# A change to a kernel

A Trainium2 kernel in raw Bass. Each change is traced through the code before it is run; then its result is given, and at the end why.

## The inputs

The reference program's inputs, by name, type and shape:

~~~text
L0_attn_hidden_states: float32 [32, 256, 128]
L0_attn_Wq: float32 [128, 128]
L0_attn_bq: float32 [128]
L0_attn_Wk: float32 [128, 128]
L0_attn_bk: float32 [128]
L0_attn_Wv: float32 [128, 128]
L0_attn_bv: float32 [128]
L0_attn_rel_bias: float32 [32, 16]
L0_ffn_w_up: float32 [512, 128]
L0_ffn_w_down: float32 [128, 512]
L1_attn_w_attn: float32 [128, 384]
L1_attn_b_attn: float32 [384]
L1_attn_w_proj: float32 [128, 128]
L1_attn_b_proj: float32 [128]
L1_ffn_Wr: float32 [128, 8]
L1_ffn_W1: float32 [8, 128, 512]
L1_ffn_b1: float32 [8, 512]
L1_ffn_W2: float32 [8, 512, 128]
L1_ffn_b2: float32 [8, 128]
L2_attn_W_in: float32 [512, 128]
L2_attn_conv_w: float32 [256, 1, 4]
L2_attn_conv_b: float32 [256]
L2_attn_W_x: float32 [96, 256]
L2_attn_W_dt: float32 [256, 64]
L2_attn_b_dt: float32 [256]
L2_attn_log_A: float32 [256, 16]
L2_attn_D_param: float32 [256]
L2_attn_W_out: float32 [128, 256]
L2_attn_ln_w: float32 [128]
L2_attn_ln_b: float32 [128]
L2_ffn_router_weight: float32 [32, 128]
L2_ffn_e_score_bias: float32 [32]
L2_ffn_gate_up_proj: float32 [32, 128, 128]
L2_ffn_down_proj: float32 [32, 128, 64]
L2_ffn_shared_gate_w: float32 [128, 128]
L2_ffn_shared_up_w: float32 [128, 128]
L2_ffn_shared_down_w: float32 [128, 128]
L3_attn_Wz: float32 [128, 128]
L3_attn_bz: float32 [128]
L3_attn_Wh: float32 [128, 128]
L3_attn_bh: float32 [128]
L3_attn_swish_beta: float32 []
L3_attn_ln_gamma: float32 [128]
L3_attn_ln_beta: float32 [128]
L3_ffn_U1: float32 [128, 32]
L3_ffn_V1: float32 [32, 512]
L3_ffn_b1: float32 [512]
L3_ffn_U2: float32 [512, 32]
L3_ffn_V2: float32 [32, 128]
L3_ffn_b2: float32 [128]
~~~

## The kernel

This version passes the check below. Parts that the changes do not touch are left out, as marked.

~~~python
import math
from contextlib import ExitStack
import numpy as np
import concourse.bass as bass
from concourse import mybir
F32 = mybir.dt.float32
BF16 = mybir.dt.bfloat16
HOST_BF16 = mybir.dt.np(BF16)
ALU = mybir.AluOpType
ACT = mybir.ActivationFunctionType
AX = mybir.AxisListType
P = 128
B, S, D = 32, 256, 128
# ... lines 14 to 17 left out
def wait(eng, sem, value):
    if not isinstance(value, int) or value > 0:
        eng.wait_ge(sem, value)
# ... lines 21 to 105 left out
def attention(nc, res, name, w, causal, held):
# ... lines 107 to 110 left out
    BAND = 160
    FIRST = 8
    K0Q, K1Q = S, (P if causal else S)
    with ExitStack() as ctx:
# ... lines 115 to 137 left out
        SA = [sc.ps(f"SA{i}", [P, 2 * S]) for i in range(2)]
# ... lines 139 to 174 left out
        else:
# ... lines 176 to 179 left out
            bias = BiasSetup(nc, sc, w, bmax, bexp, BAND, [Sx[0], Sx[1], SA[0]], probs)
        def pair(bank, wd):
            return bank[:, 0:2 * wd].rearrange("p (u q) -> p u q", u=2)
        with nc.Block() as block:
            @block.sync
            def _(sp):
# ... lines 186 to 188 left out
                def constants(k, sem):
# ... lines 190 to 193 left out
                    sp.wait_ge(bias.crows_stored, NPART * 16)
                    sp.dma_start(Qp[k][CROW:CROW + 6], bias.crows).then_inc(sem, 16)
# ... lines 196 to 206 left out
                def step(b, k, a, x_, m, c, p):
# ... lines 208 to 231 left out
                    if not causal and b == -3:
                        bias.store(sp)
# ... lines 234 to 291 left out
            def _(act):
                if not causal:
                    bias.load(act)
# ... lines 295 to 298 left out
                    bias.copy_lines(act)
# ... lines 300 to 317 left out
                def split(bb):
# ... lines 319 to 321 left out
                    nc.scalar.activation(qk32[:, 0:S], TURN[:, 0:S], ACT.Identity, bias=bqs[:], scale=scale)\
                        .then_inc(s["qk_ev"], 1)
                    nc.scalar.activation(qk32[:, S:2 * S], TURN[:, S:2 * S], ACT.Identity, bias=bqk[:, 1:2])\
# ... lines 325 to 332 left out
                def step(b, k, a, x_, m, c, p):
                    for j in range(8):
                        if c:
# ... lines 336 to 338 left out
                            nc.scalar.activation(probs[:, at:at + 2, 0:K0Q], pair(SA[j % 2], K0Q), ACT.Exp)\
                                .then_inc(s["ea_done"], 1)
                            wait(act, s["sb_mm"], 8 * b + j + 1)
                            nc.scalar.activation(probs[:, at:at + 2, K0Q:K0Q + K1Q], pair(SB, K1Q), ACT.Exp)\
# ... lines 343 to 363 left out
                    if not causal and b == -2:
# ... lines 365 to 367 left out
                        bias.place(act)
                run_steps(act, step)
            @block.vector
            def _(v):
# ... lines 372 to 449 left out
                def step(b, k, a, x_, m, c, p):
# ... lines 451 to 458 left out
                    if not causal and b == -3:
                        bias.split(v)
# ... lines 461 to 520 left out
            def _(pe):
                if not causal:
                    bias.look_up(pe)
# ... lines 524 to 589 left out
                uses = {"T": (3, "xt_ready", 1), "K": (3, "qk_ev", 2), "Y": (-1, "yt_ev", 1),
                        "M": (1, "mrow_ready", 1), "V": (3, "v_ready", 2), "R": (-1, "pr_done", 1)}
                order = [u for u in uses if causal or u not in "YR"]
                def claim(use, b):
                    at = order.index(use)
                    for n, u in enumerate(order):
                        off, sem, times = uses[u]
                        done = b + off + (1 if n < at else 0)
                        wait(pe, s[sem], times * max(0, min(done, B)) + (1 if u == "R" else 0))
                def step(b, k, a, x_, m, c, p):
# ... lines 600 to 605 left out
                    for j in range(8):
# ... lines 607 to 612 left out
                        if m and j == LATE + 1:
                            wait(pe, s["mp_ready"], b + 2)
                            claim("M", b)
# ... lines 616 to 620 left out
                        if causal and p and j == 4:
                            wait(pe, s["cseq"], 3 * 4 * b)
                            claim("Y", b)
# ... lines 624 to 626 left out
                        if causal and p and j == 7:
                            wait(pe, s["yt_ev"], b)
                            wait(pe, s["bplaced"], NPART * 16)
                            claim("R", b)
# ... lines 631 to 636 left out
                        if b == -2 and j == LATE:
                            pe.wait_ge(s["consts"], (BUF if causal else 6) * 16)
                            if not causal:
                                pe.wait_ge(bias.placed, 16)
# ... lines 641 to 646 left out
                        if not causal and b == -1 and j == LATE:
                            pe.wait_ge(s["thr_ready"], 2)
                            pe.wait_ge(bias.band_placed, NPART * 16)
# ... lines 650 to 661 left out
                        if a and j == 5:
                            claim("V", b)
# ... lines 664 to 671 left out
                        if a and j == 0:
                            wait(pe, s["xn_ready"], 2 * bb + 2)
                            claim("T", b)
# ... lines 675 to 677 left out
                        if a and j == 1:
                            wait(pe, s["xt_ready"], bb + 1)
                            claim("K", b)
# ... lines 681 to 695 left out
        self.NPART, self.N = NPART, N = 3, 512
# ... lines 697 to 711 left out
        NPART, N, lparts = self.NPART, self.N, self.lparts
# ... lines 713 to 718 left out
        N = self.N
# ... lines 720 to 731 left out
        N, line = self.N, self.line
# ... lines 733 to 736 left out
        N, line, lrest, lparts, seq = self.N, self.line, self.lrest, self.lparts, self.seq
# ... lines 738 to 778 left out
def ternary_ffn(nc, res, name):
    x, ident = res["x"], res["ident"]
    C = 4
    norm_factors(nc, res, name + "n", then="rms")
    with ExitStack() as ctx:
# ... lines 784 to 793 left out
        U = [sc.ps(f"U{i}", [P, GT]) for i in range(3)]
# ... lines 795 to 842 left out
        def _(act):
            def step(g, k, on):
# ... lines 845 to 848 left out
                if on(1):
                    wait(act, sq_done, C * g)
                    wait(act, down_mm, g)
                    for c in range(C):
                        n = C * (g + 1) + c
                        wait(act, up_mm, n + 1)
                        nc.scalar.activation(hT[(k + 1) % 2][:, c], U[(C * (k + 1) + c) % 2][:],
# ... lines 856 to 858 left out
        def _(pe):
            def step(g, k, on):
# ... lines 861 to 866 left out
                if on(1):
                    wait(pe, xt_ready, g + 2)
                    for c in range(C):
                        n = C * (g + 1) + c
                        wait(pe, gelu, n - 1)
                        nc.tensor.matmul(U[(C * (k + 1) + c) % 2][:], wu[:, c], xnT[(k + 1) % 2][:],
# ... lines 873 to 891 left out
    def load(sp, only=None):
# ... lines 893 to 903 left out
def routed_weights(nc, res, w):
    return held_weights(nc, res, "routed", {"wr": [P, 32], "bias": [P, G, 32], "fresh": [P, G, 32],
                                            "wg": [P, 17, P], "wu": [P, 17, P],
                                            "wd": [P, 17, P]}, w)
def state_weights(nc, res, w):
    half, vec = [P, 2, P], [P, 2]
    return held_weights(nc, res, "state", {"win": [P, 4, P], "cw": [P, 4, 2 * P], "la": [P, 2, 16], "cbias": vec,
                                           "bdt": vec, "dpar": vec, "lnw": [P, 1], "lnb": [P, 1], "wdl": half,
                                           "wbc": half, "wdt": half, "wout": half, "sel": ([P, 32, P], BF16)}, w)
def lowrank_ffn(nc, res, name, out):
    x, ident = res["x"], res["ident"]
    C, R = 4, 32
# ... lines 916 to 918 left out
    with ExitStack() as ctx:
# ... lines 920 to 925 left out
        U = [sc.ps(f"U{c}", [P, GT]) for c in range(C)]
# ... lines 927 to 965 left out
        def _(act):
            act.wait_ge(loaded, LOADS)
            def step(g, k, on):
# ... lines 969 to 972 left out
                if on(1):
                    wait(act, up_mm, g + 2)
                    wait(act, q_mm, g)
                    for c in range(C):
                        nc.scalar.activation(hT[(k + 1) % 2][:, c], U[c][:], ACT.Gelu_apprx_tanh,
                                             bias=b1[:, c:c + 1]).then_inc(gelu, 1)
            straight(act, step, GROUPS, 3)
        @block.tensor
        def _(pe):
            pe.wait_ge(loaded, LOADS)
            def step(g, k, on):
                if on(1):
                    wait(pe, p_ready, g + 2)
                    wait(pe, gelu, C * (g + 1))
                    for c in range(C):
                        r = slice(R * c, R * c + R)
                        last = nc.tensor.matmul(U[c][:], v1[r, :], pT[r, :], start=True, stop=True)
# ... lines 990 to 1013 left out
def min_gru(nc, res, name, load_next):
# ... lines 1015 to 1017 left out
    with ExitStack() as ctx:
# ... lines 1019 to 1024 left out
        keep, gate = ([sc.sb(f"{n}{i}", [P, GT]) for i in range(2)] for n in ("keep", "gate"))
# ... lines 1026 to 1041 left out
        def _(act):
            act.wait_ge(nb, 3)
            def step(g, k, on):
# ... lines 1045 to 1051 left out
                if on(2):
                    wait(act, z_mm, g + 3)
                    wait(act, y_ready, g + 1)
                    nc.scalar.activation(keep[k][:], Z[k][:], ACT.Sigmoid, bias=nbz[:], scale=-1.0).then_inc(gates, 1)
                    nc.scalar.activation(gate[k][:], Z[k][:], ACT.Sigmoid, bias=bz[:]).then_inc(gates, 1)
                if on(0):
                    wait(act, nmr_ready, g + 1)
                    wait(act, yg_ready, 2 * g - 1)
                    for t in range(G):
                        nc.scalar.activation(yn[:, t], Y[k][:, t], ACT.Identity, bias=nmr[:, t:t + 1],
                                             scale=root[:, t:t + 1]).then_inc(yn_ready, 1)
                if on(3):
                    b = g + 3
                    wait(act, xn_used, b - 1)
                    for t in range(G):
                        at = b * G + t
                        nc.scalar.activation(xn[b % 2][:, t], x[:, at], ACT.Identity, bias=shift[:, at:at + 1],
# ... lines 1069 to 1087 left out
        def _(v):
# ... lines 1089 to 1094 left out
            def step(g, k, on):
                if on(1):
# ... lines 1097 to 1100 left out
                    nc.vector.scalar_tensor_tensor(out=new[:], in0=HH[j][:], scalar=bh[:], in1=gate[j][:],
# ... lines 1102 to 1150 left out
def expert_choice(nc, res, name, w, load_next):
    x, ident = res["x"], res["ident"]
    E, C = 8, 4
    N = TILES * P
# ... lines 1155 to 1164 left out
    with ExitStack() as outer:
# ... lines 1166 to 1183 left out
        with ExitStack() as ctx:
# ... lines 1185 to 1199 left out
            U = [sc.ps(f"U{i}", [P, GT]) for i in range(2)]
# ... lines 1201 to 1306 left out
            def _(act):
# ... lines 1308 to 1311 left out
                def gelus(n):
                    e = n // QUARTERS
                    wait(act, down_mm, n - 1)
                    for c in range(C):
                        act.wait_ge(up_mm, n * C + c + 1)
                        nc.scalar.activation(hT[n % 2][:, c], U[c % 2][:], ACT.Gelu,
                                             bias=b1[:, e, c:c + 1]).then_inc(gelu, 1)
# ... lines 1319 to 1324 left out
            def _(pe):
# ... lines 1326 to 1340 left out
                def up(n):
                    e = n // QUARTERS
                    pe.wait_ge(xt_ready, n + 1)
                    for c in range(C):
                        wait(pe, gelu, n * C + c - 1)
                        nc.tensor.matmul(U[c % 2][:], w1[:, e, c * P:c * P + P], xnT[n % 2][:],
# ... lines 1347 to 1377 left out
def router_scores(nc, res, so, name, w, wts, E, loads, late_loads, keep):
    x, ident = res["x"], res["ident"]
    with ExitStack() as ctx:
# ... lines 1381 to 1403 left out
        def _(act):
# ... lines 1405 to 1411 left out
            nc.scalar.activation(wts[:], wts[:], ACT.Exp).then_inc(exped, 1)
# ... lines 1413 to 1458 left out
        same, before, tcol, loaded = held
# ... lines 1460 to 1559 left out
    before = same & (r[:, None] < r[None, :])
# ... lines 1561 to 1563 left out
def routed_experts(nc, res, name, load_next):
# ... lines 1565 to 1568 left out
    with ExitStack() as ctx:
        sc = Scope(nc, ctx, name)
        held, loaded, LOADS = res["routed"]
        wr, bias, fresh, wg, wu, wd = (held[n] for n in "wr bias fresh wg wu wd".split())
# ... lines 1573 to 1620 left out
        def _(v):
# ... lines 1622 to 1639 left out
            def router_b(b):
# ... lines 1641 to 1644 left out
                then(b, nc.vector.tensor_tensor(cor[:], e[:], bias[:], ALU.add))
# ... lines 1646 to 1702 left out
        def _(act):
# ... lines 1704 to 1707 left out
            def exps(b):
                wait(act, s["exp_in"], b + 1)
                nc.scalar.activation(e[:], e[:], ACT.Exp).then_inc(s["exped"], 1)
# ... lines 1711 to 1714 left out
            def silus(g, j, q):
# ... lines 1716 to 1718 left out
                nc.scalar.activation(sg[k][:], GB[k][:], ACT.Silu).then_inc(s["silu"], 1)
# ... lines 1720 to 1759 left out
                nc.tensor.matmul(GB[k][:], wg[:, q], xnT[j][:], start=True, stop=True).then_inc(s["g_mm"], 1)
                wait(pe, s["mul_done"], n - 1)
                nc.tensor.matmul(UB[k][:], wu[:, q], xnT[j][:], start=True, stop=True).then_inc(s["u_mm"], 1)
            turn(0)
            logits(0, 0)
            turn_weights(0)
            up(0, 0, 0)
            def step(g, j, q, more, nxt):
                n, k = g * NQ + q, (j + q) % 2
                if more:
                    if q == 1:
                        turn(g + 1)
                    if q == 3:
                        logits(g + 1, 1 - j)
                    if q == 11:
                        turn_weights(g + 1)
                if nxt:
                    up(*nxt)
                if q == 0:
                    wait(pe, s["added"], g - 1)
                    nc.tensor.matmul(OUT[j][:].rearrange("p t d -> p (t d)"), zero[:, 0:P], zero[:], start=True, stop=False)
                wait(pe, s["mul_done"], n + 1)
                for t in range(G):
                    last = nc.tensor.matmul(OUT[j][:, t], hm[k][:, t * P:t * P + P], wd[:, q], start=False,
                                            stop=(q == NQ - 1 and t == G - 1))
                last.then_inc(s["down_mm"], 1)
            by_group(pe, step, GROUPS, NQ)
def routed_constants():
    fresh = np.ones((P, G, 32), np.float32)
    fresh[:, :, 0] = 0.0
    return {"fresh": fresh}
def state_space(nc, res, name, load_next):
    x, ident = res["x"], res["ident"]
    NB, N, CH = GT // S, 16, 2
    with ExitStack() as ctx:
        sc = Scope(nc, ctx, name)
        held, loaded, LOADS = res["state"]
        win, wk, wdl, wbc, wdt, wout = (held[n] for n in "win cw wdl wbc wdt wout".split())
        cbias, bdt, dpar, lnw, lnb, la, sel = (held[n] for n in "cbias bdt dpar lnw lnb la sel".split())
        A = sc.sb("A", [P, CH, N])
        shift, grow, lower = (sc.sb(n, [P, TILES]) for n in ("shift", "grow", "lower"))
        tmp, dif, var = (sc.sb(n, [P, TILES]) for n in ("tmp", "dif", "var"))
        PADW = S + 3
        xn = sc.sb("xn", [P, G, D])
        xnp = sc.sb("xnp", [P, NB, PADW])
        u = [sc.sb(f"u{i}", [P, CH, GT]) for i in range(2)]
        sz = [sc.sb(f"sz{i}", [P, CH, GT]) for i in range(2)]
        dtA = [sc.sb(f"dtA{i}", [P, CH, GT]) for i in range(2)]
        dtu = [sc.sb(f"dtu{i}", [P, CH, GT]) for i in range(2)]
        et, least = sc.sb("et", [P, CH, GT]), sc.sb("least", [P, 1])
        dtl, bf, br = sc.sb("dtl", [P, GT]), sc.sb("bf", [P, GT]), sc.sb("br", [P, GT])
        bc = [sc.sb(f"bc{i}", [P, GT], BF16) for i in range(2)]
        Q = 4
        inp = [sc.sb(f"inp{i}", [P, CH, GT]) for i in range(Q)]
        Bs = [sc.sb(f"Bs{i}", [P, GT]) for i in range(Q)]
# ... lines 1815 to 1821 stand in the diff
        Y = [sc.ps(f"Y{c}", [P, GT]) for c in range(CH)]
        CC = sc.ps("CC", [P, GT])
        M = sc.ps("M", [P, GT])
        brows = nc.dram_tensor(name + "_brows", [2, 2 * N, GT], F32, kind="Internal").ap()
        names = ("set_up seta part var_ready root_ready factored xn_ready f_mm m_read u_ready sz_ready pseq rest_copied bc_ready capped ln_done dt_done dtu_done "
# ... lines 1827 to 1834 stand in the diff
        def by_vector(m):
            return m // N * (N - len(MOVED)) + sum(n not in MOVED for n in range(m % N + 1))
        def by_pool(m):
            return m // N * len(MOVED) + sum(n in MOVED for n in range(m % N + 1))
        def wait_product(eng, m):
            if m >= 0 and m % N in MOVED:
                wait(eng, s["mulC_pool"], by_pool(m))
            elif m >= 0:
                wait(eng, s["mulC"], by_vector(m))
        @block.sync
        def _(sp):
            def step(g, k, on):
# ... lines 1847 to 1854 stand in the diff
                            wait(sp, s["b_out"], 16 * (g + 2))
                        kk, nn = (k, n + 3) if n < N - 3 else ((k + 1) % 2, n + 3 - N)
                        wait(sp, s["mulB"], g * N + (n + 3) + 1 - Q)
                        sp.dma_start(Bs[nn % Q][:], bass.AP(brows.tensor, (kk * 2 * N + nn) * GT, [[0, P], [1, GT]]))\
                            .then_inc(b_in[nn % Q], 16)
                    if on(1) and n == N - 2:
                        wait(sp, s["mulC_pool"], len(MOVED) * (g + 1))
                        for i, nn in enumerate(MOVED):
                            sp.dma_start(Cs[i][:], bass.AP(brows.tensor, ((k + 1) % 2 * 2 * N + N + nn) * GT,
                                                           [[0, P], [1, GT]])).then_inc(s["c_in"], 16)
            straight(sp, step, GROUPS, 1, back=1)
# ... lines 1866 to 1880 stand in the diff
                wait(pool, b_in[n % Q], 16 * (m // Q + 1))
                wait(pool, s["dtu_done"], m // N + 1)
                wait(pool, s["scanned"], m + 1 - Q)
                nc.gpsimd.tensor_tensor(inp[n % Q][:], dtu[k][:], Bs[n % Q][:].unsqueeze(1).to_broadcast([P, CH, GT]),
                                        ALU.mult).then_inc(s["mulB"], 1)
            def cap(b):
                wait(pool, s["m_read"], U * b + ET_AT)
                nc.gpsimd.tensor_scalar(et[:], et[:], CAP, 0.0, ALU.min, ALU.max).then_inc(s["capped"], 1)
            def mulC(m, n):
                wait(pool, s["c_in"], 16 * len(MOVED) * (m // N + 1))
                wait(pool, s["scanned"], m + 1)
                wait(pool, s["y_mm"], CH * (m + 1 - Q))
                C = Cs[MOVED.index(n)][:].unsqueeze(1).to_broadcast([P, CH, GT])
                nc.gpsimd.tensor_tensor(hc[n % Q][:], h[n % 2][:], C, ALU.mult).then_inc(s["mulC_pool"], 1)
            def steps(b, j):
                wait(pool, s["dt_done"], b + 1)
                nc.gpsimd.tensor_tensor(dtu[j][:], dtA[j][:], u[j][:], ALU.mult).then_inc(s["dtu_done"], 1)
                wait(pool, s["dtu_done"], b + 1)
                nc.gpsimd.memset(dtA[j][:].rearrange("p c (b s) -> p (c b) s", b=NB)[:, :, 0:1], 1e25)\
                    .then_inc(s["dt_ready"], 1)
            def step(g, k, on):
                for n in range(N):
                    if n < N - 2 and on(0):
# ... lines 1904 to 1917 stand in the diff
        @block.scalar
        def _(act):
            act.wait_ge(loaded, LOADS)
            nc.scalar.activation(A[:], la[:], ACT.Exp).then_inc(s["seta"], 1)
            def root(i, lo, hi):
                wait(act, s["var_ready"], i)
                nc.scalar.activation(tmp[:, lo:hi], var[:, lo:hi], ACT.Sqrt).then_inc(s["root_ready"], 1)
            def first():
                root(1, 0, G)
                root(2, 0, G)
                wait(act, s["factored"], 3)
                for t in range(G):
                    nc.scalar.activation(xn[:, t], x[:, t], ACT.Identity, bias=shift[:, t:t + 1],
                                         scale=res["rstd2"][:, t:t + 1]).then_inc(s["xn_ready"], 1)
                wait(act, s["f_mm"], 1)
                wait(act, s["set_up"], 1)
                nc.scalar.activation(xnp[:, :, 3:PADW], M[:].rearrange("p (b s) -> p b s", b=NB), ACT.Identity,
                                     bias=lnb[:], scale=lnw[:]).then_inc(s["m_read"], 1)
                root(3, G, TILES)
                wait(act, s["f_mm"], 2)
                nc.scalar.activation(u[0][:, 0], Y[0][:], ACT.Identity, bias=cbias[:, 0:1]).then_inc(s["m_read"], 1)
                root(4, G, TILES)
                wait(act, s["f_mm"], 3)
                nc.scalar.activation(u[0][:, 1], Y[1][:], ACT.Identity, bias=cbias[:, 1:2]).then_inc(s["m_read"], 1)
                wait(act, s["m_read"], 3)
                nc.scalar.activation(u[0][:], u[0][:], ACT.Silu).then_inc(s["u_ready"], 1)
                wait(act, s["f_mm"], 4)
                nc.scalar.activation(dtl[:], CC[:], ACT.Copy).then_inc(s["m_read"], 1)
                for c, bank in ((0, M), (1, Y[0])):
                    wait(act, s["f_mm"], 5 + c)
                    nc.scalar.activation(et[:, c], bank[:], ACT.Exp, bias=bdt[:, c:c + 1]).then_inc(s["m_read"], 1)
                wait(act, s["f_mm"], 7)
                nc.scalar.activation(bf[:], Y[1][:], ACT.Copy)
                nc.scalar.activation(bc[0][:], Y[1][:], ACT.Copy).then_inc(s["m_read"], 1)
                wait(act, s["capped"], 1)
                nc.scalar.activation(et[:], et[:], ACT.Ln, bias=1.0).then_inc(s["ln_done"], 1)
                wait(act, s["ln_done"], 1)
                nc.scalar.activation(dtA[0][:], et[:], ACT.Identity, bias=least[:]).then_inc(s["dt_done"], 1)
                wait(act, s["pseq"], 0 + 1)
                nc.scalar.activation(bc[0][64:P], br[64:P], ACT.Copy).then_inc(s["rest_copied"], 1)
# ... lines 1958 to 1966 stand in the diff
                    wait(act, s["f_mm"], U * (b - 1) + 1)
                    if b == 1:
                        wait(act, s["factored"], 6)
                    for t in range(G):
                        at = b * G + t
                        nc.scalar.activation(xn[:, t], x[:, at], ACT.Identity, bias=shift[:, at:at + 1],
                                             scale=res["rstd2"][:, at:at + 1]).then_inc(s["xn_ready"], 1)
                if n == 1:
                    wait(act, s["f_mm"], U * b + 1)
                    nc.scalar.activation(xnp[:, :, 3:PADW], M[:].rearrange("p (b s) -> p b s", b=NB), ACT.Identity,
                                         bias=lnb[:], scale=lnw[:]).then_inc(s["m_read"], 1)
                if n in (3, 5):
                    c = (n - 3) // 2
                    wait(act, s["y_read"], CH * g)
                    wait(act, s["f_mm"], U * b + 2 + c)
                    nc.scalar.activation(u[j][:, c], M[:], ACT.Identity, bias=cbias[:, c:c + 1]).then_inc(s["m_read"], 1)
                if n == 6:
                    wait(act, s["m_read"], U * b + 3)
                    nc.scalar.activation(u[j][:], u[j][:], ACT.Silu).then_inc(s["u_ready"], 1)
# ... lines 1986 to 2003 stand in the diff
                    wait(act, s["scanned"], N * (b - 1))
                    nc.scalar.activation(dtA[j][:], et[:], ACT.Identity, bias=least[:]).then_inc(s["dt_done"], 1)
                if n in (11, 12):
                    c = n - 11
# ... lines 2008 to 2019 stand in the diff
                    nc.scalar.activation(x[:, at], x[:, at], ACT.Identity, bias=lower[:, at:at + 1],
                                         scale=grow[:, at:at + 1]).then_inc(s["grown"], 1)
            def decay(m, n, k):
                wait(act, s["scanned"], m - 1)
                if m == 1:
                    wait(act, s["m_read"], U)
                for c in range(CH):
                    nc.scalar.activation(dA[m % 2][:, c], dtA[k][:, c], ACT.Exp, scale=A[:, c, n:n + 1])\
                        .then_inc(s["dA_done"], 1)
            def step(g, k, on):
                if g < 0:
                    first()
                for n in range(N):
                    if n < N - 2 and on(0):
                        decay(g * N + (n + 2), n + 2, k)
                    if n >= N - 2 and on(1):
                        if n == N - 2:
                            wait(act, s["dt_ready"], g + 2)
# ... lines 2038 to 2045 stand in the diff
        @block.vector
        def _(v):
            stats, mean, rstd, rstd2 = res["stats"], res["mean"], res["rstd"], res["rstd2"]
            nc.vector.memset(least[:], DT_MIN)
            nc.vector.memset(xnp[:], 0.0).then_inc(s["set_up"], 1)
            v.wait_ge(loaded, LOADS)
            for c in range(CH):
                nc.vector.tensor_scalar(diag[:, c], ident[:], dpar[:, c:c + 1], None, ALU.mult)
            for c in range(CH):
                for t in range(4):
                    last = nc.vector.tensor_tensor(wk[:, t, c * P:c * P + P], win[:, c], wk[:, t, c * P:c * P + P], ALU.mult)
            last.then_inc(s["set_up"], 1)
            v.wait_ge(s["seta"], 1)
            nc.vector.tensor_scalar(A[:], A[:], -1.0, None, ALU.mult).then_inc(s["set_up"], 1)
            done = [0]
            def then(ins):
                done[0] += 1
                ins.then_inc(s["part"], 1)
                v.wait_ge(s["part"], done[0])
            def factors(i, lo, hi):
                r = slice(lo, hi)
                me, ce, mo, co = (stats[:, r, j] for j in (1, 2, 4, 5))
                nc.vector.tensor_tensor(tmp[:, r], me, mo, ALU.add)
                nc.vector.tensor_tensor(dif[:, r], me, mo, ALU.subtract)
                then(nc.vector.tensor_tensor(var[:, r], ce, co, ALU.add))
                nc.vector.tensor_scalar(mean[:, r], tmp[:, r], 0.5, None, ALU.mult)
                then(nc.vector.scalar_tensor_tensor(out=dif[:, r], in0=dif[:, r], scalar=0.25, in1=dif[:, r],
                                                    op0=ALU.mult, op1=ALU.mult))
                then(nc.vector.scalar_tensor_tensor(out=dif[:, r], in0=var[:, r], scalar=1.0 / D, in1=dif[:, r],
                                                    op0=ALU.mult, op1=ALU.add))
                nc.vector.tensor_scalar(var[:, r], dif[:, r], EPS, None, ALU.add).then_inc(s["var_ready"], 1)
                v.wait_ge(s["root_ready"], 2 * i + 1)
                then(nc.vector.reciprocal(rstd[:, r], tmp[:, r]))
                then(nc.vector.tensor_tensor(var[:, r], rstd[:, r], rstd[:, r], ALU.mult))
                then(nc.vector.tensor_tensor(dif[:, r], dif[:, r], var[:, r], ALU.mult))
                nc.vector.tensor_scalar(var[:, r], dif[:, r], EPS, None, ALU.add).then_inc(s["var_ready"], 1)
                nc.vector.scalar_tensor_tensor(out=lower[:, r], in0=mean[:, r], scalar=-1.0, in1=rstd[:, r],
                                               op0=ALU.mult, op1=ALU.mult).then_inc(s["factored"], 1)
                nc.vector.tensor_scalar(grow[:, r], rstd[:, r], 1.0, None, ALU.add).then_inc(s["factored"], 1)
                v.wait_ge(s["root_ready"], 2 * i + 2)
                then(nc.vector.reciprocal(dif[:, r], tmp[:, r]))
                then(nc.vector.tensor_tensor(rstd2[:, r], dif[:, r], rstd[:, r], ALU.mult))
                nc.vector.scalar_tensor_tensor(out=shift[:, r], in0=mean[:, r], scalar=-1.0, in1=rstd2[:, r],
                                               op0=ALU.mult, op1=ALU.mult).then_inc(s["factored"], 1)
            for part, (lo, hi, back) in enumerate(res["back"]):
                v.wait_ge(back, 16)
                for t in range(lo, hi):
                    last = nc.vector.bn_stats(stats[:, t, :], x[:, t, :])
                then(last)
                if part == 0:
# ... lines 2096 to 2102 stand in the diff
                nc.vector.tensor_tensor(dtu[0][:], dtA[0][:], u[0][:], ALU.mult).then_inc(s["dtu_done"], 1)
                wait(v, s["dtu_done"], 1)
                nc.vector.memset(dtA[0][:].rearrange("p c (b s) -> p (c b) s", b=NB)[:, :, 0:1], 1e25)\
                    .then_inc(s["dt_ready"], 1)
            def finish(g, k, n):
                xs = x[:, g * G:g * G + G, :]
                if n == 0:
                    wait(v, s["y_mm"], (g + 1) * N * CH)
                    wait(v, s["out_mm"], g)
                    wait(v, s["sz_ready"], g + 1)
                    for c in range(CH):
                        nc.vector.tensor_tensor(yy[:, c], Y[c][:], sz[k][:, c], ALU.mult).then_inc(s["y_read"], 1)
                if n == N:
                    wait(v, s["out_mm"], g + 1)
                    wait(v, s["grown"], G * (g + 1))
                    nc.vector.tensor_tensor(xs, xs, M[:].rearrange("p (t d) -> p t d", t=G), ALU.add)\
                        .then_inc(s["summed"], 1)
                    wait(v, s["summed"], g + 1)
                    row_stats(nc, res, g)
            def step(g, k, on):
                if on(0):
                    wait(v, s["dt_ready"], g + 1)
                for n in range(N):
                    m = g * N + n
                    if on(0):
                        wait(v, s["mulB"], m + 1)
                        wait(v, s["dA_done"], CH * (m + 1))
                        wait_product(v, m - 2)
                        nc.vector.tensor_tensor_scan(h[n % 2][:].rearrange("p c q -> p (c q)"),
                                                     dA[m % 2][:].rearrange("p c q -> p (c q)"),
                                                     inp[n % Q][:].rearrange("p c q -> p (c q)"), 0.0,
                                                     ALU.mult, ALU.add).then_inc(s["scanned"], 1)
                    if on(-2) and n == 0:
                        finish(g - 2, k, N)
                    if on(-1):
                        finish(g - 1, (k + 1) % 2, n)
                    if on(0) and n not in MOVED:
                        wait(v, s["cc_mm"], by_vector(m))
                        wait(v, s["scanned"], m + 1)
                        wait(v, s["y_mm"], CH * (m + 1 - Q))
                        nc.vector.tensor_tensor(hc[n % Q][:], h[n % 2][:], CC[:].unsqueeze(1).to_broadcast([P, CH, GT]),
                                                ALU.mult).then_inc(s["mulC"], 1)
            first()
            straight(v, step, GROUPS, 0, back=1)
            finish(GROUPS - 1, (GROUPS - 1) % 2, N)
        @block.tensor
        def _(pe):
            pe.wait_ge(loaded, LOADS)
            def first():
                wait(pe, s["xn_ready"], G)
                for t in range(G):
                    last = nc.tensor.transpose(M[:, t * P:t * P + P], xn[:, t], ident[:])
                last.then_inc(s["f_mm"], 1)
                wait(pe, s["set_up"], 2)
                wait(pe, s["m_read"], 1)
                for c in range(CH):
                    for t in range(4):
                        last = nc.tensor.matmul(Y[c][:].rearrange("p (b s) -> p b s", b=NB), wk[:, t, c * P:c * P + P],
                                                xnp[:, :, t:t + S], start=(t == 0), stop=(t == 3))
                    last.then_inc(s["f_mm"], 1)
                wait(pe, s["u_ready"], 1)
                for c in range(CH):
                    last = nc.tensor.matmul(CC[:], wdl[:, c], u[0][:, c], start=(c == 0), stop=(c == CH - 1))
                last.then_inc(s["f_mm"], 1)
                wait(pe, s["m_read"], 4)
                for c, bank in ((0, M), (1, Y[0])):
                    nc.tensor.matmul(bank[:], wdt[:, c], dtl[:], start=True, stop=True).then_inc(s["f_mm"], 1)
                for c in range(CH):
                    last = nc.tensor.matmul(Y[1][:], wbc[:, c], u[0][:, c], start=(c == 0), stop=(c == CH - 1))
                last.then_inc(s["f_mm"], 1)
                wait(pe, s["m_read"], 5)
                for c, bank in ((0, M[:]), (1, dA[1][:, 1])):
                    nc.tensor.matmul(bank.rearrange("p (b s) -> p b s", b=NB), win[:, CH + c], xnp[:, :, 3:PADW],
                                     start=True, stop=True).then_inc(s["f_mm"], 1)
            def claim(b, i):
                if i == 0:
                    wait(pe, s["summed"], b - 2)
                wait(pe, s["m_read"], U * b + i)
            def front(g, k, n):
                b, j = g + 1, (k + 1) % 2
                if n == 1:
                    wait(pe, s["xn_ready"], G * (b + 1))
                    claim(b, 0)
                    for t in range(G):
                        last = nc.tensor.transpose(M[:, t * P:t * P + P], xn[:, t], ident[:])
                    last.then_inc(s["f_mm"], 1)
                if n in (2, 3, 4, 5):
                    c, half = divmod(n - 2, 2)
                    if not half:
                        claim(b, 1 + c)
                    out = M[:].rearrange("p (b s) -> p b s", b=NB)
                    for t in (2 * half, 2 * half + 1):
                        last = nc.tensor.matmul(out, wk[:, t, c * P:c * P + P], xnp[:, :, t:t + S],
# ... lines 2196 to 2211 stand in the diff
                    claim(b, 7 + c)
                    out = M[:].rearrange("p (b s) -> p b s", b=NB)
                    nc.tensor.matmul(out, win[:, CH + c], xnp[:, :, 3:PADW], start=True, stop=True)\
                        .then_inc(s["f_mm"], 1)
            def spread_C(m, n, k):
                wait(pe, s["mulC"], by_vector(m) - 1)
                nc.tensor.matmul(CC[:], sel[:, N + n], bc[k][:], start=True, stop=True).then_inc(s["cc_mm"], 1)
            def step(g, k, on):
                if g < 0:
                    first()
                for n in range(N):
                    if on(0) and n < N - 1 and n + 1 not in MOVED:
                        spread_C(g * N + (n + 1), n + 1, k)
                    if on(1) and n == N - 1:
                        wait(pe, s["bc_ready"], g + 2)
                        spread_C(g * N + N, 0, (k + 1) % 2)
                    if on(1) and g >= 0:
                        front(g, k, n)
                    if on(-1) and n == 13:
                        wait(pe, s["y_read"], CH * g)
                        if on(1):
                            wait(pe, s["m_read"], U * (g + 1) + 9)
                        for t in range(G):
                            for c in range(CH):
                                last = nc.tensor.matmul(M[:, t * P:t * P + P], yy[:, c, t * P:t * P + P],
                                                        wout[:, c], start=(c == 0), stop=(c == CH - 1))
# ... lines 2238 to 2244 stand in the diff
                                nc.tensor.matmul(Y[c][:], diag[:, c], u[k][:, c], start=True, stop=False)
                        wait_product(pe, g * N + n)
                        for c in range(CH):
                            nc.tensor.matmul(Y[c][:], ident[:], hc[n % Q][:, c], start=False, stop=(n == N - 1))\
                                .then_inc(s["y_mm"], 1)
            straight(pe, step, GROUPS, 1, back=1)
def state_constants():
    sel = np.zeros((P, 32, P), HOST_BF16)
    for r in (*range(32), *range(64, P)):
        sel[r, r % 32] = 1.0
    return {"bsel": sel}
def program(nc, a, out):
    with ExitStack() as ctx:
        sc = Scope(nc, ctx, "g")
        res = {"x": sc.sb("x", [P, TILES, D]), "stats": sc.sb("stats", [P, TILES, 6]),
               "mean": sc.sb("mean", [P, TILES]), "rstd": sc.sb("rstd", [P, TILES]), "rstd2": sc.sb("rstd2", [P, TILES]),
               "ident": sc.sb("ident", [P, P]), "identb": sc.sb("identb", [P, P], BF16),
               "ones": sc.sb("ones", [P, P]),
               "ident_in": a["c_ident"], "identb_in": a["c_identb"], "out": out}
        res["scope"] = sc
        with ExitStack() as first:
            res["held"] = attention_buffers(nc, first, a)
            for stage in (l0_attn, l0_ffn, l1_attn):
                stage(nc, res, a)
        for stage in (l1_ffn, l2_attn, l2_ffn, l3_attn, l3_ffn):
            stage(nc, res, a)
def l0_attn(nc, res, a):
    attention(nc, res, "a0", {"x": a["x"], "wqkv": a["L0_qkv"], "bqk": a["L0_bqk"], "bv": a["L0_bv"],
                              "rel": a["L0_attn_rel_bias"], "hot": a["c_hot"], "flip": a["c_flip"],
                              "krows": a["c_krows"], "up": a["L0_up"], "down": a["L0_down"]}, False, res["held"])
def l1_attn(nc, res, a):
    norm_factors(nc, res, "n2")
    attention(nc, res, "a2", {"zrows": a["c_zrows"]}, True, res["held"])
def l0_ffn(nc, res, a):
    ternary_ffn(nc, res, "f1")
def l3_ffn(nc, res, a):
    lowrank_ffn(nc, res, "f7", res["out"])
def l1_ffn(nc, res, a):
    w = {n: a["L2_" + n] for n in "win cw wdl wbc wdt wout cbias bdt dpar lnw lnb la".split()}
    load_next = state_weights(nc, res, {**w, "sel": a["c_bsel"]})
    expert_choice(nc, res, "f3", {"wr": a["L1_ffn_Wr"], "w1": a["L1_w1"], "b1": a["L1_b1"], "w2": a["L1_w2"],
                                  "b2": a["L1_b2"], **{n: a["c_" + n] for n in "same before iota slot tcol".split()}}, load_next)
def l3_attn(nc, res, a):
    load_next = lowrank_weights(nc, res, {n: a["L3_" + n] for n in ("u1", "v1", "u2", "v2", "b1", "b2")})
    min_gru(nc, res, "a6", load_next)
def l2_attn(nc, res, a):
    w = {n: a["L2f_" + n] for n in "wr bias wg wu wd".split()}
    load_next = routed_weights(nc, res, {**w, "fresh": a["c_fresh"]})
    state_space(nc, res, "a4", load_next)
def l2_ffn(nc, res, a):
    load_next = gru_weights(nc, res, {"wz": a["L3_attn_Wz"], "wh": a["L3_attn_Wh"], "bz": a["L3_bz"], "bh": a["L3_bh"],
                                      "swish": a["L3_swish"], "gamma": a["L3_gamma"], "beta": a["L3_beta"]})
    routed_experts(nc, res, "f5", load_next)
def padded(a, rows, cols):
# ... lines 2299 to 2301 left out
def layout(i):
# ... lines 2303 to 2353 left out
    for n, part, shared in (("wg", 0, "gate"), ("wu", 1, "up")):
# ... lines 2355 to 2374 left out
~~~

## The check

Each version is built for the chip and then run in the instruction-level simulator with its race detector on. The run must end, and the outputs must be finite and agree with the reference within bounds. A version can fail by a data race, a semaphore race, a deadlock, NaN or inf, wrong values, a read of memory that it has not written, or a refusal by the build. The simulator fills memory that was never written with NaN and refuses most reads of bytes that still belong to an earlier tile. The race detector takes semaphore waits and drains, with what follows from them, as order. Queue order serves between TensorE's matmuls and transposes, except in the row-tile case below; on another engine it does not order a compute instruction's write after an earlier compute instruction's read, whatever the distance. It also counts as data races, when nothing orders them, two engines on one PSUM bank and 32-partition quadrant, reads included; two matmuls from different row tiles of one tiling mode into one bank and quadrant; and two Pool instructions in which different Q7 cores both read or both write the same 16 partitions, the cores being counted from each operand's start partition. A wait on an engine's compute instruction covers its earlier compute instructions. Most reads of SBUF or PSUM bytes last written under another tensor's name are refused, padding included.

## Change 1, to the kernel above

~~~diff
--- before.py
+++ after.py
@@ -1815,7 +1815,7 @@
         h = [sc.sb(f"h{i}", [P, CH, GT]) for i in range(2)]
         hc = [sc.sb(f"hc{i}", [P, CH, GT]) for i in range(Q)]
         yy = sc.sb("yy", [P, CH, GT])
-        MOVED = (2, 5)
+        MOVED = (0, 6)
         Cs = [sc.sb(f"Cs{i}", [P, GT]) for i in range(len(MOVED))]
         diag = sc.sb("diag", [P, CH, P])
         dA = [sc.ps(f"dA{i}", [P, CH, GT]) for i in range(2)]
@@ -1827,8 +1827,7 @@
                  "dt_ready b_out cc_mm dA_done mulB scanned mulC c_in mulC_pool y_mm y_read out_mm grown summed").split()
         s = {n: sc.sem(n) for n in names}
         block = ctx.enter_context(nc.Block())
-        U, BF_AT, ET_AT = 9, 5, 7
-        BF_FIRST, ET_FIRST = 7, 6
+        U, BF_AT, ET_AT = 9, 7, 6
         b_in = [sc.sem(f"b_in{i}") for i in range(Q)]
         DT_MIN, DT_MAX = 0.001, 0.1
         CAP = math.expm1(DT_MAX - DT_MIN)
@@ -1847,8 +1846,8 @@
                 if 1 <= g <= 6:
                     load_next(sp, g - 1)
                 for n in range(N):
-                    if on(1) and n == 9:
-                        wait(sp, s["m_read"], U * (g + 1) + (BF_AT if g >= 0 else BF_FIRST))
+                    if on(1) and n == 11:
+                        wait(sp, s["m_read"], U * (g + 1) + BF_AT)
                         sp.dma_start(brows[(k + 1) % 2], bf[0:2 * N, :]).then_inc(s["b_out"], 16)
                     if on(0) if n < N - 3 else on(1):
                         if n == N - 3:
@@ -1866,15 +1865,16 @@
         @block.gpsimd
         def _(pool):
             def rest_of_rows(b, j):
-                wait(pool, s["m_read"], U * b + (BF_AT if b else BF_FIRST))
+                wait(pool, s["m_read"], U * b + BF_AT)
                 wait(pool, s["rest_copied"], b)
-                wait(pool, s["mulB"], N * (b - 1) + 13)
+                wait(pool, s["mulB"], N * (b - 1) + 14)
+                wait(pool, s["capped"], b + 1 if b else 0)
                 nc.gpsimd.tensor_tensor(br[64:P], bf[64:P], bc[j][64:P], ALU.subtract).then_inc(s["pseq"], 1)
                 wait(pool, s["pseq"], b + 1)
             def last_rows(b, j):
                 wait(pool, s["rest_copied"], b + 1)
-                wait(pool, s["mulB"], N * (b - 1) + 15)
-                wait(pool, s["capped"], b + 1 if b else 0)
+                wait(pool, s["mulB"], N * (b - 1) + 16)
+                wait(pool, s["dt_ready"], b + 1 if b else 0)
                 nc.gpsimd.tensor_tensor(bc[j][96:P], br[96:P], bc[j][96:P], ALU.subtract).then_inc(s["bc_ready"], 1)
                 wait(pool, s["bc_ready"], b + 1)
             def mulB(m, n, k):
@@ -1904,14 +1904,14 @@
                         mulB(g * N + (n + 2), n + 2, k)
                     if n - 1 in MOVED and on(0):
                         mulC(g * N + n - 1, n - 1)
-                    if on(1) and n == 10:
+                    if on(1) and n == 10 and g >= 0:
+                        cap(g + 1)
+                    if on(1) and n == 11:
                         rest_of_rows(g + 1, (k + 1) % 2)
-                    if on(1) and n == 12:
+                    if on(1) and n == 12 and g >= 0:
+                        steps(g + 1, (k + 1) % 2)
+                    if on(1) and n == 13:
                         last_rows(g + 1, (k + 1) % 2)
-                    if on(1) and n == 11 and g >= 0:
-                        cap(g + 1)
-                    if on(1) and n == 13 and g >= 0:
-                        steps(g + 1, (k + 1) % 2)
                     if n >= N - 2 and on(1):
                         mulB(g * N + (n + 2), n + 2 - N, (k + 1) % 2)
             straight(pool, step, GROUPS, 1, back=1)
@@ -1958,9 +1958,9 @@
                 for c, bank in ((0, M[:]), (1, dA[1][:, 1])):
                     wait(act, s["f_mm"], 8 + c)
                     nc.scalar.activation(sz[0][:, c], bank, ACT.Copy).then_inc(s["m_read"], 1)
-            def first_gate():
-                wait(act, s["m_read"], U)
-                nc.scalar.activation(sz[0][:], sz[0][:], ACT.Silu).then_inc(s["sz_ready"], 1)
+            def gate(g, k):
+                wait(act, s["m_read"], U * (g + 1))
+                nc.scalar.activation(sz[k][:], sz[k][:], ACT.Silu).then_inc(s["sz_ready"], 1)
             def front(g, k, n):
                 b, j = g + 1, (k + 1) % 2
                 if n == 0:
@@ -1986,18 +1986,18 @@
                 if n == 7:
                     wait(act, s["f_mm"], U * b + 4)
                     nc.scalar.activation(dtl[:], M[:], ACT.Copy).then_inc(s["m_read"], 1)
-                if n == 8:
-                    wait(act, s["f_mm"], U * b + 5)
+                if n in (8, 9):
+                    c = n - 8
+                    wait(act, s["f_mm"], U * b + 5 + c)
+                    wait(act, s["dt_done"], b)
+                    nc.scalar.activation(et[:, c], M[:], ACT.Exp, bias=bdt[:, c:c + 1]).then_inc(s["m_read"], 1)
+                if n == 10:
+                    wait(act, s["f_mm"], U * b + 7)
                     wait(act, s["bc_ready"], b)
                     wait(act, s["b_out"], 16 * b)
                     nc.scalar.activation(bf[:], M[:], ACT.Copy)
                     nc.scalar.activation(bc[j][:], M[:], ACT.Copy).then_inc(s["m_read"], 1)
-                if n in (9, 10):
-                    c = n - 9
-                    wait(act, s["f_mm"], U * b + 6 + c)
-                    wait(act, s["dt_done"], b)
-                    nc.scalar.activation(et[:, c], M[:], ACT.Exp, bias=bdt[:, c:c + 1]).then_inc(s["m_read"], 1)
-                if n == 12:
+                if n == 11:
                     wait(act, s["capped"], b + 1)
                     nc.scalar.activation(et[:], et[:], ACT.Ln, bias=1.0).then_inc(s["ln_done"], 1)
                     wait(act, s["ln_done"], b + 1)
@@ -2008,12 +2008,9 @@
                     wait(act, s["y_read"], CH * g)
                     wait(act, s["f_mm"], U * b + 8 + c)
                     nc.scalar.activation(sz[j][:, c], M[:], ACT.Copy).then_inc(s["m_read"], 1)
-                if n == 11:
+                if n == 12:
                     wait(act, s["pseq"], b + 1)
                     nc.scalar.activation(bc[j][64:P], br[64:P], ACT.Copy).then_inc(s["rest_copied"], 1)
-                if n == 13:
-                    wait(act, s["m_read"], U * b + 9)
-                    nc.scalar.activation(sz[j][:], sz[j][:], ACT.Silu).then_inc(s["sz_ready"], 1)
             def grow_rows(g):
                 for t in range(G):
                     at = g * G + t
@@ -2038,8 +2035,8 @@
                         decay(g * N + (n + 2), n + 2 - N, (k + 1) % 2)
                     if on(1) and g >= 0:
                         front(g, k, n)
-                    if g == 0 and n == 1:
-                        first_gate()
+                    if on(0) and n == 6:
+                        gate(g, k)
                     if on(-1) and n == 2:
                         grow_rows(g - 1)
             straight(act, step, GROUPS, 1, back=1)
@@ -2096,7 +2093,7 @@
                     factors(0, 0, G)
             factors(1, G, TILES)
             def first():
-                wait(v, s["m_read"], ET_FIRST)
+                wait(v, s["m_read"], ET_AT)
                 nc.vector.tensor_scalar(et[:], et[:], CAP, 0.0, ALU.min, ALU.max).then_inc(s["capped"], 1)
                 wait(v, s["dt_done"], 1)
                 wait(v, s["u_ready"], 1)
@@ -2196,16 +2193,16 @@
                                                 start=(t == 0), stop=(t == 3))
                     if half:
                         last.then_inc(s["f_mm"], 1)
-                if n in (7, 8):
-                    i, wt = ((3, wdl), (4, wbc))[n - 7]
+                if n in (7, 10):
+                    i, wt = (3, wdl) if n == 7 else (6, wbc)
                     wait(pe, s["u_ready"], b + 1)
                     claim(b, i)
                     for c in range(CH):
                         last = nc.tensor.matmul(M[:], wt[:, c], u[j][:, c], start=(c == 0), stop=(c == CH - 1))
                     last.then_inc(s["f_mm"], 1)
-                if n in (9, 10):
-                    c = n - 9
-                    claim(b, 5 + c)
+                if n in (8, 9):
+                    c = n - 8
+                    claim(b, 4 + c)
                     nc.tensor.matmul(M[:], wdt[:, c], dtl[:], start=True, stop=True).then_inc(s["f_mm"], 1)
                 if n in (11, 12):
                     c = n - 11
@@ -2238,7 +2235,7 @@
                         last.then_inc(s["out_mm"], 1)
                     if on(0):
                         if n == 0 and g == 0:
-                            wait(pe, s["m_read"], BF_FIRST)
+                            wait(pe, s["m_read"], BF_AT)
                         if n == 0:
                             wait(pe, s["y_read"], CH * g)
                             for c in range(CH):
~~~

### Trace

1. The hunks in order:
- `MOVED` goes from (2, 5) to (0, 6). It sets which n use Pool and `Cs`, and alters `by_vector` and `by_pool`.
- `BF_AT, ET_AT` become 7, 6, and the FIRST constants go.
- sync: the `brows` store moves from n == 9 to n == 11.
- Pool: `rest_of_rows` and `last_rows` get new counts on `mulB`, `capped`, `dt_ready`. `cap`, rest, `steps`, last now run at n = 10, 11, 12, 13.
- Scalar: `first_gate` becomes `gate(g, k)` on `sz[k]` at n == 6. `et` moves to n = 8, 9, `bf`/`bc` to 10, Ln to 11, the rest copy to 12.
- Vector `first`: `ET_AT`.
- TensorE: `wdt` moves to n = 8, 9 and `wbc` to 10, with new claims on M. The first-group wait on `m_read` uses `BF_AT`.

2. Is the renumbering of `m_read` consistent? In the Scalar `first()` the order is xnp 1, u 2 and 3, dtl 4, et 5 and 6, bf/bc 7, sz 8 and 9. In `front` it is now xnp (n=1), u (3, 5), dtl (7), et (8, 9), bf/bc (10), sz (11, 12), which gives the same numbers. On TensorE `f_mm` runs 1; 2, 3; 4 (`wdl`); 5, 6 (`wdt`); 7 (`wbc`); 8, 9. The Scalar waits `U * b + 5 + c` and `U * b + 7` match. The claims 4+c, 6 and 7+c each cover the last reader of M. This part agrees.

3. Can the new order deadlock? Take g = 0, b = 1. Pool n=10 `cap` waits `m_read` 9+6 = 15, given by Scalar n=9. Scalar n=11 waits `capped` 2, given by that cap. Pool n=11 waits `m_read` 16 (Scalar n=10), `mulB` 14 (its own product for n+2 = 13, just issued) and `capped` 2. Scalar n=12 waits `pseq` 2 from there. Pool n=12 `steps` waits `dt_done` 2 from Scalar n=11. Pool n=13 waits `rest_copied` 2 from Scalar n=12, `mulB` 16 (its product for 15, issued first in that trip) and `dt_ready` 2 from `steps`, the first one being Vector's in `first()`. At b = 0 the conditional waits fall to 0. No cycle appears.

4. Does the sync move starve a B load? At g = 0, n = 11 sync waits `m_read` 16, met by Scalar n=10, whose `decay` for index 12 needs `scanned` 11. The B rows up to 13 were issued by sync trip 10. So the wait can be met.

5. Is `gate` ordered? At g = 0, n = 6 it waits `m_read` 9, at g = 1 it waits 18; both cover the two copies into `sz[k]`. `finish` waits `sz_ready` g + 1, and each g with on(0) supplies one. The copies into `sz[j]` wait `y_read` CH * g, which covers Vector's reads of that slot two groups back. Closed by those waits.

6. The Pool side of `MOVED` = (0, 6): `mulC` runs at n = 1 and n = 7. For m = 0 it waits `c_in` 32, `scanned` 1 and a non-positive `y_mm`. Sync loads both `Cs` at g = -1, n = 14, after `b_out` was awaited at n = 13. The scan for m = 2 overwrites `h[0]` and calls `wait_product(v, 0)`, which waits `mulC_pool` for `by_pool(0)` = 1. The reload waits `mulC_pool` 2 * (g + 1). This side holds.

7. Does TensorE skip every moved n? The general line is `if on(0) and n < N - 1 and n + 1 not in MOVED`, which treats n + 1 = 1..15. Index 0 comes by the other branch, `if on(1) and n == N - 1:` then `spread_C(g * N + N, 0, (k + 1) % 2)`, and that has no test of `MOVED`. With 0 in `MOVED`, the matmul for C row 0 is still issued into `CC` and still increments `cc_mm`, while Vector skips n = 0 by `if on(0) and n not in MOVED`.

8. Counts for the first group. At g = -1, n = 15 `spread_C(0, 0, ..)` waits `by_vector(0) - 1` = 0 - 1, so nothing; `cc_mm` becomes 1 with row 0 in `CC`. At g = 0, n = 0 `spread_C(1, 1, ..)` waits `by_vector(1) - 1` = 0, again nothing; `cc_mm` becomes 2 with row 1. At n = 1 `spread_C(2, 2, ..)` waits `mulC` 1, and `cc_mm` becomes 3.

9. What does Vector wait for? At m = 1 it waits `cc_mm` for `by_vector(1)` = 1, met by the row 0 matmul alone. Its other waits are `scanned` 2, `y_mm` 2 * (2 - 4) < 0, `mulB` 2, `dA_done` 4, `dt_ready` 1. Does one of them follow from the row 1 matmul? `scanned` is Vector's own, `mulB` Pool's, `dA_done` Scalar's; Scalar's first decays wait on `dt_ready`, `m_read` and `scanned`, and Pool's products on DMA, `dtu_done` and `scanned`. None passes through the second `cc_mm`. So Vector's read of `CC[:]` and TensorE's write of row 1 into the same bank are unordered.

10. Does the offset heal? At m = 2 Vector waits `cc_mm` 2, met by row 1, while the row 2 matmul waits only `mulC` 1, the product of m = 1. The read of `CC` for m = 2 and the write of row 2 are again unordered. At the group end, `spread_C(16, 0, ..)` waits `by_vector(16) - 1` = 13, yet the product of n = 15 is number 14, so `CC` can be overwritten before its read. From there the surplus grows by one per group. The Trainium skill's PSUM page says that a TensorE write and a VectorE access on one bank and quadrant at once is a collision which the hardware does not arbitrate.

11. Could this show as something else first? `cc_mm` has a single incrementer in queue order, so no semaphore race comes of it. Extra increments only release waits sooner, so no hang. No shape or tensor is new, so the build has nothing to refuse. Wrong C rows would also give wrong values, but the unordered access to `CC` comes earlier, in the first group.

12. Weighing: the reordering of the front closes on its counts. Moving index 0 to Pool leaves the `n == N - 1` spread unguarded, and `cc_mm` then runs one ahead of `by_vector`. The forecast is a data race on `CC` between TensorE's matmul and Vector's product, at m = 1 or 2, with wrong values behind it.

Verdict before the run: it fails with a data race (chance of passing: 3 in 100).

### Result

The version failed with a data race.

~~~text
PsumBankConflict: PSUM bank conflict (core 0): DVE READ(a4_CC) and the earlier PE WRITE(a4_CC) both use PSUM bank 6, partitions 0-31, and nothing orders them: the earlier instruction is PE instruction #11251 and engine DVE is only synchronized with PE instructions through #11250.
Prior Instruction I-38020 :  PE Matmult out=[dt.float32@a4_CC_set:[[512, 128], [1, 512]]] in=[dt.bfloat16@a4_bc0_set:[[512, 128], [1, 512]], dt.bfloat16@g_state_sel_set+2176:[[4096, 128], [1, 128]]] start_tensor_calc=True stop_tensor_calc=True tile_size=(128, 128) tile_position=(0, 0)  update:S[a4_cc_mm]++1
Current Instruction I-35860 : DVE TensorTensor wait:S[a4_scanned]>=2 out=[dt.float32@a4_hc1_set:[[1024, 128], [1, 1024]]] in=[dt.float32@a4_h1_set:[[1024, 128], [1, 1024]], dt.float32@a4_CC_set:[[512, 128], [0, 2], [1, 512]]] op=AluOpType.mult  update:S[a4_mulC]++1
~~~

## Trying a fix

Step 7 found it: the unguarded `n == N - 1` spread of row 0. In the message PE #11251 is the row 1 matmul, while Vector, with `scanned` 2 and writing `a4_hc1`, is synchronized only through PE #11250, row 0. The spread needs the `MOVED` test; its `bc_ready` wait must stay.

~~~diff
--- before.py
+++ after.py
@@ -2222,5 +2222,6 @@
                     if on(1) and n == N - 1:
                         wait(pe, s["bc_ready"], g + 2)
-                        spread_C(g * N + N, 0, (k + 1) % 2)
+                        if 0 not in MOVED:
+                            spread_C(g * N + N, 0, (k + 1) % 2)
                     if on(1) and g >= 0:
                         front(g, k, n)
~~~

Row 1 becomes the first spread, so `cc_mm` 1 matches `by_vector(1)`. Row 17 waits `mulC` 14, the product of index 15, before it overwrites `CC`. The kept `bc_ready` wait still precedes the next group's row 1. Pool supplies `mulC_pool` 1 for index 0 from `scanned` 1, so no cycle appears. The reordered front closes on its counts; a fault in it that the first race hid remains the main risk. Chance of passing: 90 in 100.

The patched version passed the check.

The run confirms that the guarded spread ends the race on `CC`; the reordered front passed only together with it, and the patched version was not run on a chip. The patch cures the fault and gives up no overlap and no part of the change. It drops a matmul whose result no product needs, as Pool takes C row 0 from `Cs`. The reading of PE #11250 as row 0 rests on the left-out loop order, so it is likely. The printed lines show no other place to mend.

## Why change 1 failed

The deciding rule comes from the check and the Trainium skill's PSUM page: two engines on one bank and quadrant must be ordered. In the first kernel `MOVED = (2, 5)` left index 0 to Vector, so the spread at `n == N - 1` was consumed and counted. A chip would be exposed, as that page says colliding reads return wrong data; whether the accesses overlap in time there is not run.

The trace in hindsight. The forecast was right. Step 7 decided it by finding the row 0 spread without a test of `MOVED`; steps 8 and 9 turned it into counts, and both hold.

Recounted: `by_vector(1)` = 1, `by_vector(2) - 1` = 1, `by_vector(16) - 1` = 13 against 14 products, `mulB` 14 and 16, `m_read` 15 and 16.

The result settles step 12's "at m = 1 or 2" as m = 1. The patched version, which changes only the spread, bears out steps 2 to 6 on the reordered front, as far as the simulator tests it. Step 10's later races share the cause and are gone there. Wrong values behind the race are not run. The definitions of `straight` and `on`, from which the steps take their group indices and the start at g = -1, are in left-out lines; the message's `a4_bc0` and `a4_scanned` 2 agree with that reading for the first group.

To carry over. When an index moves to another engine, check each place that produces data for that index, wrap-around branches for the next group included, and recount the producer's semaphore against the consumer's count formula.
